# A change to a kernel

A Trainium2 kernel in raw Bass. Each change is traced through the code before it is run; then its result is given, and at the end why.

## The kernel

This version passes the check below. Parts that the changes do not touch are left out, as marked.

~~~python
import concourse.bass as bass
from concourse import mybir
from contextlib import ExitStack
def audio_tower_program(nc, x_t, conv_wr, conv_wi, phases, in_w, in_b, a_w, b_w, b_b, c_w, c_b, d_w, d_b,
                        ln_w, ln_b, out_w, out_b, w_gat, att_src, att_dst, b_gat, gamma, beta,
                        w1, b1, w2, b2, edges, out):
    fp32, bf16 = mybir.dt.float32, mybir.dt.bfloat16
    u32, i32 = mybir.dt.uint32, mybir.dt.int32
    ALU, ACT, AX = mybir.AluOpType, mybir.ActivationFunctionType, mybir.AxisListType
    ds = bass.ds
    P = 128
    B, T, C, H = 16, 735, 64, 128
    TAPS = 16
    TP = 736
    M = B * T
    MP = B * TP
    NB = MP // P
    XC = 750 * B
    CH = 512
    NC = MP // CH
    HEADS, EXPERTS = 4, 4
    F = HEADS * EXPERTS
    ROW = HEADS + F
    SLOTS = 40
    NE = edges.shape[1] * P // 2
    ET = NE // P
    ITERS = 64
    TI = ET // ITERS
    STEPS = 2 * TP // ITERS
    SC = STEPS * B
    GR, GS = 4, TI // 4
    FAR = float(1 << 23)
# ... lines 33 to 40 left out
    with ctx:
        def sb(name, shape, dt=fp32):
            return ctx.enter_context(nc.sbuf_tensor(name, shape, dt))
        def sem(name):
            return ctx.enter_context(nc.semaphore(name))
        XT = sb("XT", [P, XC])
        X = sb("X", [P, MP])
        HS = sb("HS", [P, B + MP])
        src_ids = sb("src_ids", [P, ET], mybir.dt.uint16)
        dst_lohi = sb("dst_lohi", [P, ET + 8, 2], bf16)
        ranks = sb("ranks", [P, ET])
        rows = sb("rows", [P, NB, ROW])
# ... lines 53 to 71 left out
        wr = sb("wr", [P, TAPS // 2, P])
        wi = sb("wi", [P, TAPS // 2, C])
# ... lines 74 to 76 left out
        inw = sb("inw", [P, H])
        aw, bw, cw, dw = [sb(n, [P, 2, H]) for n in ("aw", "bw", "cw", "dw")]
        cols = sb("cols", [P, 16])
        brow = sb("brow", [1, 2 * H])
        outw = sb("outw", [P, P])
        wgat = sb("wgat", [P, F])
# ... lines 83 to 87 left out
        ident = sb("ident", [P, P])
        ident_b = sb("ident_b", [P, P], bf16)
        before = sb("before", [P, P])
        ones_row = sb("ones_row", [1, CH])
        mean64 = sb("mean64", [P, P])
        mean128 = sb("mean128", [P, P])
        eps_col = sb("eps_col", [P, 1])
        onehot = sb("onehot", [P, 8, 2, P], bf16)
        onehot_T = sb("onehot_T", [P, 4, P])
        earlier = sb("earlier", [P, 2, P], bf16)
        counts = sb("counts", [P, 2, P])
        junk = sb("junk", [P, 2, P], bf16)
        rank = sb("rank", [P, TI])
        over = sb("over", [P, GS])
# ... lines 102 to 114 stand in the diff
        window = sb("window", [P, 1])
        degree = sb("degree", [P, 2])
        degrees = sb("degrees", [P, 2, NB])
# ... lines 118 to 149 left out
        bank = [ctx.enter_context(nc.psum_tensor(f"bank{k}", [P, 512], fp32)) for k in range(8)]
        IN_B, C_B, D_B, LN_W, LN_B, OUT_B, B1, CD_B = 0, 1, 3, 5, 7, 9, 10, 14
        ATT_S, ATT_D, BGAT, GAMMA, BETA = range(5)
        s_par = sem("params_loaded")
        s_edge = sem("edges_loaded")
        s_x = [sem(f"x_loaded{k}") for k in range(2)]
        s_const = sem("constants_made")
# ... lines 157 to 161 left out
        s_prep = sem("edges_prepared")
        s_oh = sem("onehot_ready")
        s_tr = sem("onehot_transposed")
        s_te = sem("onehot_T_copied")
        s_pair = sem("pairs_ready")
        s_early = sem("earlier_ready")
        s_rps = sem("rank_products_ready")
        s_cnt = sem("counts_updated")
        s_cc = sem("counts_copied")
        s_rk = sem("ranks_ready")
        s_ix = sem("slot_indices_ready")
        s_sc = [sem(f"scattered{g}") for g in range(GR)]
        s_bx = sem("scan_input_ready")
        s_pre = sem("scan_product_ready")
        s_h = sem("state_ready")
# ... lines 177 to 186 left out
        class Steps:
            def __init__(self, eng, sem):
                self.eng, self.sem, self.n, self.off, self.loops = eng, sem, 0, None, []
            def did(self, ins):
                ins.then_inc(self.sem, 1)
                self.n += 1
                return ins
            def last(self):
                self.eng.wait_ge(self.sem, self.n if self.off is None else self.off + self.n)
            def link(self, ins):
                self.did(ins)
                self.last()
            def enter(self, off, per):
                self.loops.append((self.off, per, self.n))
                self.off = off
            def leave(self, times):
                self.off, per, at = self.loops.pop()
                assert self.n - at == per, (self.n - at, per)
                self.n = at + times * per
        names = {}
        def ev(name):
# ... lines 208 to 226 stand in the diff
            sp.dma_start(XT[0:C, :], x_t).then_inc(s_x[0], 16)
            sp.dma_start(XT[C:P, 0:XC - B], x_t[:, B:XC]).then_inc(s_x[1], 16)
            sp.wait_ge(s_ix, 4 * ITERS)
            for g in range(GR):
                sp.wait_ge(s_sc[g], ITERS * GS * 16)
# ... lines 232 to 250 left out
            sp.wait_ge(s_parked, 16 * NC)
# ... lines 252 to 267 left out
        def _(pool):
# ... lines 269 to 272 left out
            link.last()
            link.link(pool.memset(XT[C:P, XC - B:XC], 0.0))
            link.did(pool.memset(ident[:, :], 0.0))
# ... lines 276 to 286 stand in the diff
            link.did(pool.memset(mean128[:, :], 1.0 / H))
            link.did(pool.memset(eps_col[:, :], EPS))
            link.did(pool.memset(dst_lohi[:, ET:ET + 8, :], 200.0))
# ... lines 290 to 293 left out
                                        base=0, pattern=[[-1, P]], channel_multiplier=1))
            link.did(pool.affine_select(out=before[:, :], in_=before[:, :], compare_op=ALU.is_gt, fill=0.0,
# ... lines 296 to 302 stand in the diff
            pool.reg_mov(none, 0)
            pool.wait_ge(s_ell0, 16)
            with pool.Fori(0, ITERS) as i:
                for g in range(GR):
                    pool.wait_ge(s_ix, i * GR + (g + 1))
                    pool.reg_add(last_slot, none, MP * SLOTS - 1)
                    for u in range(g * GS, g * GS + GS):
                        pool.indirect_dma_start(ell, bass.IndirectOffsetOnAxis(ap=slot_ix[:, u:u + 1], axis=0),
                                                src_st[:, u:u + 1], None, bounds_check=last_slot,
                                                oob_is_err=False).then_inc(s_sc[g], 16)
# ... lines 313 to 315 left out
            pool.wait_ge(ev("gat_kept"), NC + 1)
# ... lines 317 to 328 left out
                        pool.inc_swdge_sem([done], [16 * PAIR], mode="add")
# ... lines 330 to 340 left out
            with pool.If(rounds > 1):
# ... lines 342 to 344 left out
                with pool.Fori(1, rounds) as r:
# ... lines 346 to 348 left out
                    with pool.Fori(0, RG) as g:
# ... lines 350 to 355 left out
                        pool.wait_ge(s_round_sc, GS * 16)
                        pool.inc_swdge_sem([s_round_sc], [GS * 16], mode="sub")
                        pool.sem_inc(s_round_put, 1)
                    with pool.Fori(0, NB) as b:
# ... lines 360 to 368 left out
                        pool.wait_ge(s_round_ga, SLOTS * 16)
                        pool.inc_swdge_sem([s_round_ga], [SLOTS * 16], mode="sub")
                        pool.sem_inc(s_round_rows, 1)
        @block.scalar
        def _(act):
            def col(v):
                return v.rearrange("(n o) -> n o", o=1)
            def bc(v, n):
# ... lines 377 to 382 stand in the diff
                     (w1s[0:C, :, :], w1), (w2s[:, :, :], w2),
                     (aw[:, :, :], a_w), (bw[:, :, :], b_w), (cw[:, :, :], c_w), (dw[:, :, :], d_w),
# ... lines 385 to 451 stand in the diff
                    act.wait_ge(ev("hidden_product"), c * 4 + (q + 1))
                    act.activation(hid[:, q, :], bank[q][:, :], ACT.Gelu, bias=cols[:, B1 + q:B1 + q + 1])\
                       .then_inc(ev("hidden_ready"), 1)
                act.wait_ge(s_parked, c * 16)
                for q in range(4):
                    act.wait_ge(ev("expert_product"), c * 4 + (q + 1))
                    act.activation(out_stage[:, q * EXPERTS * C:(q + 1) * EXPERTS * C], bank[4 + q][:, 0:EXPERTS * C],
                                   ACT.Copy).then_inc(ev("expert_kept"), 1)
                act.wait_ge(ev("expert_kept"), c * 4 + 4)
# ... lines 461 to 470 left out
            act.activation(gm[:, 1, :], gm[:, 0, :], ACT.Sqrt, bias=eps_col[:, :]).then_inc(ev("gate_root"), 1)
# ... lines 472 to 474 left out
        def _(dve):
            me = Steps(dve, s_dve)
            link, did = me.link, me.did
            TAU = 6.283185307179586
            dve.wait_ge(s_par, 16 * NPAR)
# ... lines 480 to 491 left out
            dve.wait_ge(s_weff, 2)
            cos = trig[:, 0, :].unsqueeze(2).to_broadcast([P, TAPS // 2, C])
# ... lines 494 to 499 stand in the diff
            QI = X[:, 4 * ET:5 * ET].bitcast(i32)
            def divide(n, by, half):
# ... lines 502 to 518 left out
            divide(Nn, P, 0.5)
            link(dve.tensor_copy(dst_lohi[:, 0:ET, 0], R))
# ... lines 521 to 540 stand in the diff
                                  in1=dst_lohi[:, ds(t, 1), :].rearrange("p a b -> p (a b)").unsqueeze(2)
                                  .to_broadcast([P, 2, P]), op=ALU.is_equal).then_inc(s_oh, 1)
# ... lines 543 to 623 stand in the diff
            did(dve.tensor_copy(block_degree[:, :], degrees[:, 1, :]))
            link(dve.tensor_reduce(out=degree[:, 0:1], in_=degrees[:, 1, :], axis=AX.X, op=ALU.max))
# ... lines 626 to 634 left out
            dve.wait_ge(ev("gat_kept"), NC)
# ... lines 636 to 799 left out
            for p in range(PIECES):
                part = back[p].rearrange("p (n e c) -> p n e c", e=EXPERTS, c=C)
# ... lines 802 to 808 left out
                dve.tensor_tensor(out=h1[:, n0:n0 + PN, :], in0=h1[:, n0:n0 + PN, :], in1=part[:, :, 0, :],
                                  op=ALU.add).then_inc(ev("out_ready"), 1)
# ... lines 811 to 922 stand in the diff
                    pe.wait_ge(ev("hidden_ready"), c * EXPERTS + e)
                    mm(bank[e][:, :], w1s[:, e, :], XT[:, ds(c * CH, CH)], start=True, stop=True)\
# ... lines 925 to 930 stand in the diff
                           start=True, stop=False)
                        last = mm(bank[4 + q][:, e * C:(e + 1) * C], ones_row[:, 0:P],
                                  b2row[:, e * C:(e + 1) * C], start=False, stop=True)
                    last.then_inc(ev("expert_product"), 1)
# ... lines 935 to 940 left out
    P = 128
# ... lines 942 to 975 left out
~~~

## The check

Each version is built for the chip and then run in the instruction-level simulator with its race detector on. The run must end, and the outputs must be finite and agree with the reference within bounds. A version can fail by a data race, a semaphore race, a deadlock, NaN or inf, wrong values, a read of memory that it has not written, or a refusal by the build. The simulator fills memory that was never written with NaN and refuses most reads of bytes that still belong to an earlier tile.

## Change 1, to the kernel above

~~~diff
--- before.py
+++ after.py
@@ -102,13 +102,12 @@
         slot_f = sb("slot_f", [P, GS])
         slot_ix = sb("slot_ix", [P, TI], u32)
         src_st = sb("src_st", [P, TI], u32)
-        s_a = sb("s_a", [P, CH])
-        s_b = sb("s_b", [P, CH])
-        s_c = sb("s_c", [P, CH])
-        s_d = sb("s_d", [P, CH])
+        space = sb("space", [P, 4 * CH])
+        s_a, s_b, s_c, n_b, n_c = [space[:, k * SC:(k + 1) * SC] for k in range(5)]
+        turned_in = [space[:, k * CH:(k + 1) * CH] for k in range(2)]
         EL = sb("EL", [P, 2, SLOTS], u32)
         FILL = HS[:, 2 * ET:2 * ET + MP * SLOTS // P].bitcast(u32)
-        CONSTS = 21
+        CONSTS = 18
         ATT_STEPS = 15
         RG = ET // GS
         MAX_ROUNDS = -(-ET * P // SLOTS)
@@ -208,19 +207,24 @@
             if name not in names:
                 names[name] = sem(name)
             return names[name]
-        for n in ("conv_ready", "y_ready", "s1_mean", "s1_square", "s1_var", "s1_root", "s1_norm", "s1_in",
-                  "x1_ready"):
+        for n in ("conv_ready", "y_ready", "s1_mean", "s1_centered", "s1_square", "s1_var", "s1_root", "s1_norm",
+                  "s1_in", "x1_ready"):
             ev(n)
         for l in range(2):
-            for n in ("mix", "sum", "mean", "square", "var", "root", "norm"):
+            for n in ("mix", "sum", "mean", "centered", "square", "var", "root", "norm"):
                 ev(f"l{l}_{n}")
-        for n in ("o_product", "h1_ready", "h1_turned", "h1_kept", "o_mean", "o_square", "o_var", "o_root",
-                  "xn_ready", "xn_kept", "gat_product", "gat_kept"):
+        for n in ("o_product", "h1_ready", "o_mean", "o_centered", "o_square", "o_var", "o_root", "xn_ready",
+                  "xn_staged", "gat_product", "gat_kept", "h1_staged", "h1_turned", "h1_kept"):
             ev(n)
         for n in ("hidden_product", "hidden_ready", "expert_product", "expert_kept", "gate_ready",
                   "gate_root", "gate_var", "gate_arg", "gate_exp", "out_ready"):
             ev(n)
-        NPAR = 26
+        NPAR = 28
+        S1 = dict(P_mean=10, V_centered=10, A_y=8, A_square=11, P_var=13, A_root=24, V_recip=26, V_norm=27,
+                  P_in=29, A_x1=29)
+        MIX = dict(P_mix=23, V_sum=23, P_mean=25, V_centered=25, A_square=26, P_var=28, A_root=28, V_recip=30,
+                   V_norm=31)
+        OUT = dict(P_out=1, V_h1=1, P_mean=3, V_centered=3, A_square=4, P_var=6, A_root=24, V_recip=26, V_xn=27)
         @block.sync
         def _(sp):
             sp.dma_start(HS[:, 0:2 * ET].bitcast(i32), edges).then_inc(s_edge, 16)
@@ -276,11 +280,8 @@
             link.did(pool.memset(before[:, :], 1.0))
             link.did(pool.memset(ones_row[:, :], 1.0))
             link.did(pool.memset(mean64[:, :], 0.0))
-            link.did(pool.memset(wr[:, :, C:P], 0.0))
-            link.did(pool.memset(outw[:, C:P], 0.0))
-            link.did(pool.memset(cols[:, OUT_B:OUT_B + 1], 0.0))
             link.last()
-            link.link(pool.memset(mean64[0:C, 0:C], 1.0 / C))
+            link.link(pool.memset(mean64[0:C, :], 1.0 / C))
             link.link(pool.memset(inw[C:P, :], 0.0))
             link.link(pool.memset(wgat[C:P, :], 0.0))
             link.link(pool.memset(w1s[C:P, :, :], 0.0))
@@ -296,7 +297,7 @@
                                         base=0, pattern=[[1, P]], channel_multiplier=-1))
             link.last()
             link.did(pool.tensor_copy(ident_b[:, :], ident[:, :]))
-            link.did(pool.memset(s_d[:, :], 0.0))
+            link.did(pool.memset(space[:, :], 0.0))
             none = pool.alloc_register("none")
             last_slot = pool.alloc_register("last_slot")
             last_row = pool.alloc_register("last_row")
@@ -377,6 +378,8 @@
                 return v.rearrange("(o n) -> o n", o=1).to_broadcast([n, v.shape[0]])
             loads = [(wr[:, :, 0:C], conv_wr), (wi[:, :, :], conv_wi), (ph[:, :], phases), (inw[0:C, :], in_w),
                      (cols[:, IN_B:IN_B + 1], col(in_b)), (outw[:, 0:C], out_w),
+                     (outw[:, C:P], out_w), (cols[0:C, OUT_B:OUT_B + 1], col(out_b)),
+                     (cols[C:P, OUT_B:OUT_B + 1], col(out_b)),
                      (wgat[0:C, :], w_gat), (brow[:, :], b_b), (b2row[:, :], b2),
                      (cols[:, C_B:C_B + 2], c_b), (cols[:, D_B:D_B + 2], d_b), (cols[:, LN_W:LN_W + 2], ln_w),
                      (cols[:, LN_B:LN_B + 2], ln_b), (cols[:, B1:B1 + 4], b1),
@@ -385,67 +388,99 @@
                      (vecs[:, ATT_S, :], bc(att_src, P)), (vecs[:, ATT_D, :], bc(att_dst, P)),
                      (vecs[:, BGAT, :], bc(b_gat, P)), (vecs[:, GAMMA, :], bc(gamma, P)),
                      (vecs[:, BETA, :], bc(beta, P))]
-            assert len(loads) == NPAR - 1
+            assert len(loads) == NPAR
             for dst, src in loads:
                 act.dma_start(dst, src).then_inc(s_par, 16)
-            act.wait_ge(s_const, CONSTS)
-            act.dma_start(cols[0:C, OUT_B:OUT_B + 1], col(out_b)).then_inc(s_par, 16)
             act.wait_ge(s_weff, 1)
             act.activation(trig[:, 0:2, :], trig[:, 2:4, :], ACT.Sin).then_inc(s_weff, 1)
             act.wait_ge(s_const, CONSTS)
-            def s1(c):
-                act.wait_ge(ev("conv_ready"), c + 1)
-                act.activation(XT[:, ds(c * CH, CH)], bank[5][:, :], ACT.Copy).then_inc(ev("y_ready"), 1)
-                act.wait_ge(ev("s1_var"), c + 1)
-                act.activation(s_c[:, :], bank[7][:, :], ACT.Sqrt, bias=eps_col[:, :]).then_inc(ev("s1_root"), 1)
-                act.wait_ge(ev("s1_in"), c + 1)
-                act.activation(X[:, ds(c * CH, CH)], bank[0][:, :], ACT.Identity, bias=cols[:, IN_B:IN_B + 1])\
-                    .then_inc(ev("x1_ready"), 1)
+            def s1(c, j):
+                if j == S1["A_y"]:
+                    act.wait_ge(ev("conv_ready"), c + 1)
+                    act.activation(XT[:, ds(c * SC, SC)], bank[3][:, 0:SC], ACT.Copy).then_inc(ev("y_ready"), 1)
+                if j == S1["A_square"]:
+                    act.wait_ge(ev("s1_centered"), c + 1)
+                    act.activation(s_b, s_a, ACT.Square).then_inc(ev("s1_square"), 1)
+                if j == S1["A_root"]:
+                    act.wait_ge(ev("s1_var"), c + 1)
+                    act.activation(s_c, bank[3][:, 0:SC], ACT.Sqrt, bias=eps_col[:, :]).then_inc(ev("s1_root"), 1)
+                if j == S1["A_x1"]:
+                    act.wait_ge(ev("s1_in"), c + 1)
+                    act.activation(X[:, ds(c * SC, SC)], bank[3][:, 0:SC], ACT.Identity,
+                                   bias=cols[:, IN_B:IN_B + 1]).then_inc(ev("x1_ready"), 1)
+            def mix(l, c, j):
+                if j == MIX["A_square"]:
+                    act.wait_ge(ev(f"l{l}_centered"), c + 1)
+                    act.activation(n_b, X[:, ds(c * SC, SC)], ACT.Square).then_inc(ev(f"l{l}_square"), 1)
+                if j == MIX["A_root"]:
+                    act.wait_ge(ev(f"l{l}_var"), c + 1)
+                    act.activation(n_c, bank[0][:, 0:SC], ACT.Sqrt, bias=eps_col[:, :])\
+                       .then_inc(ev(f"l{l}_root"), 1)
+            def output(c, j):
+                if j == OUT["A_square"]:
+                    act.wait_ge(ev("o_centered"), c + 1)
+                    act.activation(s_b, s_a, ACT.Square).then_inc(ev("o_square"), 1)
+                if j == OUT["A_root"]:
+                    act.wait_ge(ev("o_var"), c + 1)
+                    act.activation(s_c, bank[3][:, 0:SC], ACT.Sqrt, bias=eps_col[:, :]).then_inc(ev("o_root"), 1)
             act.wait_ge(s_prep, 1)
-            with act.Fori(0, NC) as c:
-                s1(c)
+            for j in range(TI):
+                s1(0, j)
             def onehot_copy(k):
-                act.activation(onehot_T[:, k % 4, :], bank[2 + k % 2][:, :].bitcast(bf16)[:, 0:P],
+                act.activation(onehot_T[:, k % 4, :], bank[2][:, :].bitcast(bf16)[:, 0:P],
                                ACT.Copy).then_inc(s_te, 1)
             def count_copy(k):
                 act.activation(counts[:, k % 2, :], bank[1][:, 0:P], ACT.Copy).then_inc(s_cc, 1)
-            for l in range(2):
-                if l == 0:
-                    act.wait_ge(s_cnt, 1)
-                    count_copy(0)
-                    for k in range(2):
-                        act.wait_ge(s_tr, k + 1)
-                        onehot_copy(k)
-                with act.Fori(l * 32, l * 32 + 32) as i:
-                    col0 = act.snap(i * SC + (B - l * MP))
-                    for j in range(TI):
-                        if j < STEPS:
-                            act.wait_ge(s_pre, i * STEPS + (j + 1))
-                            act.activation(HS[:, ds(col0 + j * B, B)], bank[0][:, j * B:j * B + B], ACT.Tanh)\
-                               .then_inc(s_h, 1)
-                        act.wait_ge(s_tr, i * TI + (j + 3))
-                        onehot_copy(j + 2)
-                        act.wait_ge(s_cnt, i * TI + (j + 2))
-                        count_copy(j + 1)
-                def root(c):
-                    act.wait_ge(ev(f"l{l}_var"), c + 1)
-                    act.activation(s_c[:, :], bank[7][:, :], ACT.Sqrt, bias=eps_col[:, :])\
-                       .then_inc(ev(f"l{l}_root"), 1)
-                with act.Fori(0, NC) as c:
-                    root(c)
-                    if l == 1:
-                        act.wait_ge(ev("h1_turned"), c + 1)
-                        act.activation(X[:, ds(c * (4 * C), 4 * C)].rearrange("p (q c) -> p q c", q=4),
-                                       bank[5][:, :].rearrange("p (q c) -> p q c", q=4)[:, :, 0:C], ACT.Copy)\
-                           .then_inc(ev("h1_kept"), 1)
-                        act.wait_ge(ev("o_var"), c + 1)
-                        act.activation(s_c[:, :], bank[7][:, :], ACT.Sqrt, bias=eps_col[:, :])\
-                           .then_inc(ev("o_root"), 1)
-                        act.wait_ge(ev("xn_ready"), c + 1)
-                        act.activation(XT[:, ds(c * CH, CH)], s_d[:, :], ACT.Copy).then_inc(ev("xn_kept"), 1)
+            act.wait_ge(s_cnt, 1)
+            count_copy(0)
+            for k in range(2):
+                act.wait_ge(s_tr, k + 1)
+                onehot_copy(k)
+            def iteration(l, i, beside):
+                col0 = i * SC + (B - l * MP)
+                if not isinstance(i, int):
+                    col0 = act.snap(col0)
+                for j in range(TI):
+                    if j < STEPS:
+                        act.wait_ge(s_pre, i * STEPS + (j + 1))
+                        act.activation(HS[:, ds(col0 + j * B, B)], bank[0][:, j * B:j * B + B], ACT.Tanh)\
+                           .then_inc(s_h, 1)
+                    act.wait_ge(s_tr, i * TI + (j + 3))
+                    onehot_copy(j + 2)
+                    act.wait_ge(s_cnt, i * TI + (j + 2))
+                    count_copy(j + 1)
+                    mix(l, i - 32 * l, j)
+                    if beside and l == 0:
+                        s1(i + 1, j)
+                    if beside and l == 1:
+                        output(i - 33, j)
+            with act.Fori(0, 31) as i:
+                iteration(0, i, True)
+            iteration(0, 31, False)
+            iteration(1, 32, False)
+            with act.Fori(33, 64) as i:
+                iteration(1, i, True)
+            for j in range(TI):
+                output(31, j)
+            def stage_xn(c, k):
+                act.activation(turned_in[k], XT[:, ds(c * CH, CH)], ACT.Copy).then_inc(ev("xn_staged"), 1)
+            act.wait_ge(ev("xn_ready"), 32)
+            stage_xn(0, 0)
+            stage_xn(1, 1)
+            with act.Fori(1, NC // 2) as i:
+                for k in range(2):
+                    act.wait_ge(ev("gat_product"), i * 2 + (k - 1))
+                    stage_xn(i * 2 + k, k)
+            act.wait_ge(ev("gat_product"), NC - 2)
+            stage_xn(NC - 1, 0)
             act.wait_ge(ev("gat_kept"), NC + 1)
             act.dma_start(table.rearrange("(b p) f -> p b f", p=P), rows[:, :, :]).then_inc(s_tab, 16)
             with act.Fori(0, NC) as c:
+                act.activation(turned_in[0], XT[:, ds(c * CH, CH)], ACT.Copy).then_inc(ev("h1_staged"), 1)
+                act.wait_ge(ev("h1_turned"), c + 1)
+                act.activation(X[:, ds(c * (4 * C), 4 * C)].rearrange("p (q c) -> p q c", q=4),
+                               bank[4][:, :].rearrange("p (q c) -> p q c", q=4)[:, :, C:P], ACT.Copy)\
+                   .then_inc(ev("h1_kept"), 1)
                 for q in range(4):
                     act.wait_ge(s_arg, c * 4 + (q + 1))
                     act.activation(pexp[:, :], parg[:, :], ACT.Exp).then_inc(s_exp, 1)
@@ -494,6 +529,7 @@
             sin = trig[:, 1, :].unsqueeze(2).to_broadcast([P, TAPS // 2, C])
             did(dve.tensor_tensor(out=wr[:, :, 0:C], in0=wr[:, :, 0:C], in1=cos, op=ALU.mult))
             link(dve.tensor_tensor(out=wi[:, :, :], in0=wi[:, :, :], in1=sin, op=ALU.mult))
+            link(dve.tensor_tensor(out=wr[:, :, C:P], in0=wr[:, :, 0:C], in1=wi[:, :, :], op=ALU.subtract))
             dve.tensor_tensor(out=wr[:, :, 0:C], in0=wr[:, :, 0:C], in1=wi[:, :, :], op=ALU.subtract).then_inc(s_weff, 1)
             dve.wait_ge(s_edge, 16)
             Nn, Q, R, Z = [X[:, k * ET:(k + 1) * ET] for k in range(4)]
@@ -521,20 +557,56 @@
             did(dve.tensor_copy(dst_lohi[:, 0:ET, 1], Q))
             me.last()
             dve.memset(HS[:, 0:B], 0.0).then_inc(s_prep, 1)
+            def s1(c, j):
+                if j == S1["V_centered"]:
+                    dve.wait_ge(ev("s1_mean"), c + 1)
+                    dve.tensor_tensor(out=s_a, in0=XT[:, ds(c * SC, SC)], in1=bank[3][:, 0:SC],
+                                      op=ALU.subtract).then_inc(ev("s1_centered"), 1)
+                if j == S1["V_recip"]:
+                    dve.wait_ge(ev("s1_root"), c + 1)
+                    did(dve.reciprocal(s_c, s_c))
+                if j == S1["V_norm"]:
+                    me.last()
+                    dve.tensor_tensor(out=s_b, in0=s_a, in1=s_c, op=ALU.mult).then_inc(ev("s1_norm"), 1)
+            def mix(l, c, j):
+                chunk = X[:, ds(c * SC, SC)]
+                if j == MIX["V_sum"]:
+                    dve.wait_ge(ev(f"l{l}_mix"), c + 1)
+                    dve.scalar_tensor_tensor(out=chunk, in0=bank[0][:, 0:SC], scalar=cols[:, CD_B + l:CD_B + l + 1],
+                                             in1=chunk, op0=ALU.add, op1=ALU.add).then_inc(ev(f"l{l}_sum"), 1)
+                if j == MIX["V_centered"]:
+                    dve.wait_ge(ev(f"l{l}_mean"), c + 1)
+                    dve.tensor_tensor(out=chunk, in0=chunk, in1=bank[0][:, 0:SC], op=ALU.subtract)\
+                       .then_inc(ev(f"l{l}_centered"), 1)
+                if j == MIX["V_recip"]:
+                    dve.wait_ge(ev(f"l{l}_root"), c + 1)
+                    did(dve.reciprocal(n_c, n_c))
+                if j == MIX["V_norm"]:
+                    me.last()
+                    link(dve.tensor_tensor(out=chunk, in0=chunk, in1=n_c, op=ALU.mult))
+                    dve.tensor_scalar(chunk, chunk, cols[:, LN_W + l:LN_W + l + 1],
+                                      cols[:, LN_B + l:LN_B + l + 1], ALU.mult, ALU.add)\
+                       .then_inc(ev(f"l{l}_norm"), 1)
+            def output(c, j):
+                if j == OUT["V_h1"]:
+                    dve.wait_ge(ev("o_product"), c + 1)
+                    y = XT[:, ds(c * SC, SC)]
+                    dve.scalar_tensor_tensor(out=y, in0=bank[3][:, 0:SC], scalar=cols[:, OUT_B:OUT_B + 1], in1=y,
+                                             op0=ALU.add, op1=ALU.add).then_inc(ev("h1_ready"), 1)
+                if j == OUT["V_centered"]:
+                    dve.wait_ge(ev("o_mean"), c + 1)
+                    dve.tensor_tensor(out=s_a, in0=XT[:, ds(c * SC, SC)], in1=bank[3][:, 0:SC],
+                                      op=ALU.subtract).then_inc(ev("o_centered"), 1)
+                if j == OUT["V_recip"]:
+                    dve.wait_ge(ev("o_root"), c + 1)
+                    did(dve.reciprocal(s_c, s_c))
+                if j == OUT["V_xn"]:
+                    me.last()
+                    dve.tensor_tensor(out=XT[0:C, ds(c * SC, SC)], in0=s_a[0:C, :], in1=s_c[0:C, :], op=ALU.mult)\
+                       .then_inc(ev("xn_ready"), 1)
             dve.wait_ge(s_const, CONSTS)
-            with dve.Fori(0, NC) as c:
-                me.enter(c * 2, 2)
-                dve.wait_ge(ev("y_ready"), c + 1)
-                dve.wait_ge(ev("s1_mean"), c + 1)
-                link(dve.tensor_tensor(out=s_a[:, :], in0=XT[:, ds(c * CH, CH)], in1=bank[6][:, :],
-                                       op=ALU.subtract))
-                dve.tensor_tensor(out=s_b[:, :], in0=s_a[:, :], in1=s_a[:, :], op=ALU.mult)\
-                   .then_inc(ev("s1_square"), 1)
-                dve.wait_ge(ev("s1_root"), c + 1)
-                link(dve.reciprocal(s_c[:, :], s_c[:, :]))
-                dve.tensor_tensor(out=s_b[:, :], in0=s_a[:, :], in1=s_c[:, :], op=ALU.mult)\
-                   .then_inc(ev("s1_norm"), 1)
-            me.leave(NC)
+            for j in range(TI):
+                s1(0, j)
             def make_onehot(t, k):
                 dve.tensor_tensor(out=onehot[:, k % 8, :, :],
                                   in0=iota[:, :].unsqueeze(1).to_broadcast([P, 2, P]),
@@ -543,81 +615,64 @@
             def keep_earlier(k):
                 dve.tensor_tensor(out=earlier[:, k % 2, :], in0=bank[4 + k % 2][:, 0:P],
                                   in1=before[:, :], op=ALU.mult).then_inc(s_early, 1)
-            for l in range(2):
-                if l == 0:
-                    for k in range(3):
-                        make_onehot(k, k)
-                    dve.wait_ge(s_pair, 1)
-                    keep_earlier(0)
-                with dve.Fori(l * 32, l * 32 + 32) as i:
-                    me.enter((i - l * 32) * (4 * GR + 1), 4 * GR + 1)
-                    for j in range(TI):
-                        dve.wait_ge(s_cnt, i * TI + (j + 1))
-                        make_onehot(i * TI + (j + 3), j + 3)
-                        dve.wait_ge(s_pair, i * TI + (j + 2))
-                        keep_earlier(j + 1)
-                        dve.wait_ge(s_rps, i * TI + (j + 1))
-                        dve.tensor_tensor_reduce(out=junk[:, j % 2, :], in0=bank[6 + j % 2][:, 0:P],
-                                                 in1=onehot[:, j % 8, 1, :], scale=1.0, scalar=0.0,
-                                                 op0=ALU.mult, op1=ALU.add, accum_out=rank[:, j:j + 1])\
-                           .then_inc(s_rk, 1)
-                        if j % GS == GS - 1:
-                            g = j // GS
-                            part = slice(g * GS, g * GS + GS)
-                            dve.wait_ge(s_rk, i * TI + (j + 1))
-                            dve.wait_ge(s_sc[g], i * (GS * 16))
-                            did(dve.tensor_scalar(over[:, :], rank[:, part], float(SLOTS), FAR, ALU.is_ge, ALU.mult))
-                            lohi = dst_lohi[:, ds(i * TI + g * GS, GS), :]
-                            link(dve.scalar_tensor_tensor(out=slot_f[:, :], in0=lohi[:, :, 1], scalar=float(P),
-                                                          in1=lohi[:, :, 0], op0=ALU.mult, op1=ALU.add))
-                            did(dve.scalar_tensor_tensor(out=slot_f[:, :], in0=slot_f[:, :],
-                                                         scalar=float(SLOTS), in1=rank[:, part],
-                                                         op0=ALU.mult, op1=ALU.add))
-                            link(dve.tensor_scalar(src_st[:, part], src_ids[:, ds(i * TI + g * GS, GS)], 1.0, None, ALU.mult))
-                            dve.tensor_tensor(out=slot_ix[:, part], in0=slot_f[:, :], in1=over[:, :], op=ALU.add)\
-                               .then_inc(s_ix, 1)
-                    link(dve.tensor_scalar(ranks[:, ds(i * TI, TI)], rank[:, :], 1.0, None, ALU.mult))
-                me.leave(32)
-                with dve.Fori(0, NC) as c:
-                    me.enter(c * (3 if l == 0 else 8), 3 if l == 0 else 8)
-                    chunk = X[:, ds(c * CH, CH)]
-                    dve.wait_ge(ev(f"l{l}_mix"), c + 1)
-                    dve.scalar_tensor_tensor(out=s_b[:, :], in0=bank[0][:, :], scalar=cols[:, CD_B + l:CD_B + l + 1],
-                                             in1=chunk, op0=ALU.add, op1=ALU.add).then_inc(ev(f"l{l}_sum"), 1)
-                    dve.wait_ge(ev(f"l{l}_mean"), c + 1)
-                    link(dve.tensor_tensor(out=s_a[:, :], in0=s_b[:, :], in1=bank[6][:, :], op=ALU.subtract))
-                    dve.tensor_tensor(out=s_b[:, :], in0=s_a[:, :], in1=s_a[:, :], op=ALU.mult)\
-                       .then_inc(ev(f"l{l}_square"), 1)
-                    dve.wait_ge(ev(f"l{l}_root"), c + 1)
-                    link(dve.reciprocal(s_c[:, :], s_c[:, :]))
-                    link(dve.tensor_tensor(out=s_a[:, :], in0=s_a[:, :], in1=s_c[:, :], op=ALU.mult))
-                    dve.tensor_scalar(chunk, s_a[:, :], cols[:, LN_W + l:LN_W + l + 1],
-                                      cols[:, LN_B + l:LN_B + l + 1], ALU.mult, ALU.add)\
-                       .then_inc(ev(f"l{l}_norm"), 1)
-                    if l == 1:
-                        y = XT[:, ds(c * CH, CH)]
-                        dve.wait_ge(ev("o_product"), c + 1)
-                        dve.scalar_tensor_tensor(out=s_b[:, :], in0=bank[0][:, :],
-                                                 scalar=cols[:, OUT_B:OUT_B + 1], in1=y,
-                                                 op0=ALU.add, op1=ALU.add).then_inc(ev("h1_ready"), 1)
-                        dve.wait_ge(ev("o_mean"), c + 1)
-                        link(dve.tensor_tensor(out=s_a[:, :], in0=s_b[:, :], in1=bank[6][:, :],
-                                               op=ALU.subtract))
-                        dve.wait_ge(ev("h1_turned"), c + 1)
-                        dve.tensor_tensor(out=s_b[:, :], in0=s_a[:, :], in1=s_a[:, :], op=ALU.mult)\
-                           .then_inc(ev("o_square"), 1)
-                        dve.wait_ge(ev("o_root"), c + 1)
-                        link(dve.reciprocal(s_c[:, :], s_c[:, :]))
-                        dve.tensor_tensor(out=s_d[:, :], in0=s_a[:, :], in1=s_c[:, :], op=ALU.mult)\
-                           .then_inc(ev("xn_ready"), 1)
-                        dve.wait_ge(ev("gat_product"), c + 1)
-                        for q in range(3):
-                            did(dve.tensor_scalar(rows[:, ds(c * 4 + q, 1), HEADS:ROW].rearrange("p a f -> p (a f)"),
-                                                  bank[4][:, q * F:(q + 1) * F], 1.0, None, ALU.mult))
-                        dve.tensor_scalar(rows[:, ds(c * 4 + 3, 1), HEADS:ROW].rearrange("p a f -> p (a f)"),
-                                          bank[4][:, 3 * F:4 * F], 1.0, None, ALU.mult).then_inc(ev("gat_kept"), 1)
-                        dve.wait_ge(ev("xn_kept"), c + 1)
-                me.leave(NC)
+            for k in range(3):
+                make_onehot(k, k)
+            dve.wait_ge(s_pair, 1)
+            keep_earlier(0)
+            def iteration(l, i, beside):
+                for j in range(TI):
+                    dve.wait_ge(s_cnt, i * TI + (j + 1))
+                    make_onehot(i * TI + (j + 3), j + 3)
+                    dve.wait_ge(s_pair, i * TI + (j + 2))
+                    keep_earlier(j + 1)
+                    dve.wait_ge(s_rps, i * TI + (j + 1))
+                    dve.tensor_tensor_reduce(out=junk[:, j % 2, :], in0=bank[6 + j % 2][:, 0:P],
+                                             in1=onehot[:, j % 8, 1, :], scale=1.0, scalar=0.0,
+                                             op0=ALU.mult, op1=ALU.add, accum_out=rank[:, j:j + 1])\
+                       .then_inc(s_rk, 1)
+                    if j % GS == GS - 1:
+                        g = j // GS
+                        part = slice(g * GS, g * GS + GS)
+                        dve.wait_ge(s_rk, i * TI + (j + 1))
+                        dve.wait_ge(s_sc[g], i * (GS * 16))
+                        did(dve.tensor_scalar(over[:, :], rank[:, part], float(SLOTS), FAR, ALU.is_ge, ALU.mult))
+                        lohi = dst_lohi[:, ds(i * TI + g * GS, GS), :]
+                        link(dve.scalar_tensor_tensor(out=slot_f[:, :], in0=lohi[:, :, 1], scalar=float(P),
+                                                      in1=lohi[:, :, 0], op0=ALU.mult, op1=ALU.add))
+                        did(dve.scalar_tensor_tensor(out=slot_f[:, :], in0=slot_f[:, :],
+                                                     scalar=float(SLOTS), in1=rank[:, part],
+                                                     op0=ALU.mult, op1=ALU.add))
+                        link(dve.tensor_scalar(src_st[:, part], src_ids[:, ds(i * TI + g * GS, GS)], 1.0, None, ALU.mult))
+                        dve.tensor_tensor(out=slot_ix[:, part], in0=slot_f[:, :], in1=over[:, :], op=ALU.add)\
+                           .then_inc(s_ix, 1)
+                    mix(l, i - 32 * l, j)
+                    if beside and l == 0:
+                        s1(i + 1, j)
+                    if beside and l == 1:
+                        output(i - 33, j)
+                link(dve.tensor_scalar(ranks[:, ds(i * TI, TI)], rank[:, :], 1.0, None, ALU.mult))
+            STAGED = 4 * GR + 1 + 2 + 1
+            with dve.Fori(0, 31) as i:
+                me.enter(i * STAGED, STAGED)
+                iteration(0, i, True)
+            me.leave(31)
+            iteration(0, 31, False)
+            iteration(1, 32, False)
+            with dve.Fori(33, 64) as i:
+                me.enter((i - 33) * STAGED, STAGED)
+                iteration(1, i, True)
+            me.leave(31)
+            for j in range(TI):
+                output(31, j)
+            def keep_h(c, k):
+                dve.wait_ge(ev("gat_product"), c + 1)
+                dve.tensor_scalar(rows[:, ds(c * 4, 4), HEADS:ROW],
+                                  bank[4 + k][:, 0:4 * F].rearrange("p (q f) -> p q f", f=F), 1.0, None, ALU.mult)\
+                   .then_inc(ev("gat_kept"), 1)
+            with dve.Fori(0, NC // 2) as i:
+                for k in range(2):
+                    keep_h(i * 2 + k, k)
+            keep_h(NC - 1, 0)
             did(dve.memset(window[:, :], 0.0))
             dve.tensor_copy(degrees[:, 0, :], bank[1][:, 0:NB]).then_inc(s_deg, 1)
             dve.wait_ge(s_deg, 2)
@@ -811,112 +866,129 @@
         @block.tensor
         def _(pe):
             mm = nc.tensor.matmul
-            def conv(c):
-                for j in range(TAPS // 2):
-                    last = mm(bank[5][:, :], wr[:, j, :], XT[:, ds(c * CH + 2 * j * B, CH)],
-                              start=(j == 0), stop=(j == TAPS // 2 - 1))
-                last.then_inc(ev("conv_ready"), 1)
+            def s1(c, j):
+                at3 = bank[3][:, 0:SC]
+                if j < TAPS // 2:
+                    if j == 0:
+                        pe.wait_ge(ev("x1_ready"), c)
+                    ins = mm(at3, wr[:, j, :], XT[:, ds(c * SC + 2 * j * B, SC)],
+                             start=(j == 0), stop=(j == TAPS // 2 - 1))
+                    if j == TAPS // 2 - 1:
+                        ins.then_inc(ev("conv_ready"), 1)
+                if j == S1["P_mean"]:
+                    pe.wait_ge(ev("y_ready"), c + 1)
+                    mm(at3, mean64[:, :], XT[:, ds(c * SC, SC)], start=True, stop=True).then_inc(ev("s1_mean"), 1)
+                if j == S1["P_var"]:
+                    pe.wait_ge(ev("s1_square"), c + 1)
+                    mm(at3, mean64[:, :], s_b, start=True, stop=True).then_inc(ev("s1_var"), 1)
+                if j == S1["P_in"]:
+                    pe.wait_ge(ev("s1_norm"), c + 1)
+                    mm(at3, inw[:, :], s_b, start=True, stop=True).then_inc(ev("s1_in"), 1)
+            def mix(l, c, j):
+                at0 = bank[0][:, 0:SC]
+                if j == MIX["P_mix"]:
+                    pe.wait_ge(s_h, c * STEPS + (l * TP + STEPS))
+                    mm(at0, cw[:, l, :], HS[:, ds(c * SC + B, SC)], start=True, stop=False)
+                    mm(at0, dw[:, l, :], X[:, ds(c * SC, SC)], start=False, stop=True).then_inc(ev(f"l{l}_mix"), 1)
+                if j == MIX["P_mean"]:
+                    pe.wait_ge(ev(f"l{l}_sum"), c + 1)
+                    mm(at0, mean128[:, :], X[:, ds(c * SC, SC)], start=True, stop=True)\
+                        .then_inc(ev(f"l{l}_mean"), 1)
+                if j == MIX["P_var"]:
+                    pe.wait_ge(ev(f"l{l}_square"), c + 1)
+                    mm(at0, mean128[:, :], n_b, start=True, stop=True).then_inc(ev(f"l{l}_var"), 1)
+            def output(c, j):
+                at3 = bank[3][:, 0:SC]
+                if j == OUT["P_out"]:
+                    pe.wait_ge(ev("xn_ready"), c)
+                    pe.wait_ge(ev("l1_norm"), c + 1)
+                    mm(at3, outw[:, :], X[:, ds(c * SC, SC)], start=True, stop=True).then_inc(ev("o_product"), 1)
+                if j == OUT["P_mean"]:
+                    pe.wait_ge(ev("h1_ready"), c + 1)
+                    mm(at3, mean64[:, :], XT[:, ds(c * SC, SC)], start=True, stop=True).then_inc(ev("o_mean"), 1)
+                if j == OUT["P_var"]:
+                    pe.wait_ge(ev("o_square"), c + 1)
+                    mm(at3, mean64[:, :], s_b, start=True, stop=True).then_inc(ev("o_var"), 1)
+            pe.wait_ge(s_const, CONSTS)
+            mm(bank[1][:, 0:P], space[0:1, 0:P], ones_row[:, 0:P], start=True, stop=True).then_inc(s_cnt, 1)
             pe.wait_ge(s_x[0], 16)
             pe.wait_ge(s_x[1], 16)
             pe.wait_ge(s_weff, 3)
-            pe.wait_ge(s_const, CONSTS)
-            conv(0)
-            def s1(c, more):
-                pe.wait_ge(ev("y_ready"), c + 1)
-                mm(bank[6][:, :], mean64[:, :], XT[:, ds(c * CH, CH)], start=True, stop=True)\
-                    .then_inc(ev("s1_mean"), 1)
-                if more:
-                    conv(c + 1)
-                pe.wait_ge(ev("s1_square"), c + 1)
-                mm(bank[7][:, :], mean64[:, :], s_b[:, :], start=True, stop=True).then_inc(ev("s1_var"), 1)
-                pe.wait_ge(ev("s1_norm"), c + 1)
-                pe.wait_ge(ev("x1_ready"), c)
-                mm(bank[0][:, :], inw[:, :], s_b[:, :], start=True, stop=True).then_inc(ev("s1_in"), 1)
-            with pe.Fori(0, NC - 1) as c:
-                s1(c, True)
-            s1(NC - 1, False)
-            pe.wait_ge(ev("x1_ready"), NC)
+            for j in range(TI):
+                s1(0, j)
             def turn(k):
-                nc.tensor.transpose(bank[2 + k % 2][:, :].bitcast(bf16)[:, 0:P],
+                nc.tensor.transpose(bank[2][:, :].bitcast(bf16)[:, 0:P],
                                     onehot[:, k % 8, 0, :], ident_b[:, :]).then_inc(s_tr, 1)
             def pairs(k):
                 mm(bank[4 + k % 2][:, 0:P], onehot_T[:, k % 4, :], onehot_T[:, k % 4, :],
                    start=True, stop=True).then_inc(s_pair, 1)
-            for l in range(2):
+            pe.wait_ge(s_oh, 1)
+            turn(0)
+            pe.wait_ge(s_te, 1)
+            pairs(0)
+            pe.wait_ge(s_oh, 2)
+            turn(1)
+            def iteration(l, i, beside):
+                c = i - 32 * l
                 if l == 0:
-                    pe.wait_ge(s_prep, 1)
-                    mm(bank[1][:, 0:P], s_d[0:1, 0:P],
-                       ones_row[:, 0:P], start=True, stop=True).then_inc(s_cnt, 1)
-                    for k in range(2):
-                        pe.wait_ge(s_oh, k + 1)
-                        turn(k)
-                    pe.wait_ge(s_te, 1)
-                    pairs(0)
-                with pe.Fori(l * 32, l * 32 + 32) as i:
-                    pe.wait_ge(s_h, i * STEPS)
-                    mm(bank[0][:, 0:SC], bw[:, l, :], X[:, ds(i * SC - l * MP, SC)], start=True, stop=False)
-                    mm(bank[0][:, 0:SC], brow[:, l * H:(l + 1) * H], ones_row[:, 0:SC], start=False, stop=True)
-                    col0 = pe.snap(i * SC - l * MP)
-                    for j in range(TI):
-                        if j < STEPS:
-                            if j:
-                                pe.wait_ge(s_h, i * STEPS + j)
-                            mm(bank[0][:, j * B:j * B + B], aw[:, l, :], HS[:, ds(col0 + j * B, B)],
-                               start=False, stop=True, skip_group_check=True).then_inc(s_pre, 1)
-                        pe.wait_ge(s_oh, i * TI + (j + 3))
-                        turn(j + 2)
-                        pe.wait_ge(s_te, i * TI + (j + 2))
-                        pairs(j + 1)
-                        pe.wait_ge(s_early, i * TI + (j + 1))
-                        pe.wait_ge(s_cc, i * TI + (j + 1))
-                        r = bank[6 + j % 2][:, 0:P]
-                        mm(r, onehot_T[:, j % 4, :], counts[:, j % 2, :], start=True, stop=False)
-                        mm(r, earlier[:, j % 2, :], onehot[:, j % 8, 1, :], start=False, stop=True)\
-                            .then_inc(s_rps, 1)
-                        mm(bank[1][:, 0:P], onehot[:, j % 8, 0, :], onehot[:, j % 8, 1, :],
-                           start=False, stop=True, skip_group_check=True).then_inc(s_cnt, 1)
-                pe.wait_ge(s_h, (l + 1) * TP)
-                pe.wait_ge(s_rk, (l + 1) * 32 * TI)
-                pe.wait_ge(s_early, (l + 1) * 32 * TI + 1)
-                pe.wait_ge(s_te, (l + 1) * 32 * TI + 2)
-                def layer(c):
-                    pe.wait_ge(ev(f"l{l}_norm"), c)
-                    if l == 1:
-                        pe.wait_ge(ev("h1_ready"), c)
-                    mm(bank[0][:, :], cw[:, l, :], HS[:, ds(c * CH + B, CH)], start=True, stop=False)
-                    mm(bank[0][:, :], dw[:, l, :], X[:, ds(c * CH, CH)], start=False, stop=True)\
-                        .then_inc(ev(f"l{l}_mix"), 1)
-                    pe.wait_ge(ev(f"l{l}_sum"), c + 1)
-                    mm(bank[6][:, :], mean128[:, :], s_b[:, :], start=True, stop=True)\
-                        .then_inc(ev(f"l{l}_mean"), 1)
-                    pe.wait_ge(ev(f"l{l}_square"), c + 1)
-                    mm(bank[7][:, :], mean128[:, :], s_b[:, :], start=True, stop=True).then_inc(ev(f"l{l}_var"), 1)
-                with pe.Fori(0, NC) as c:
-                    layer(c)
-                    if l == 1:
-                        pe.wait_ge(ev("l1_norm"), c + 1)
-                        mm(bank[0][:, :], outw[:, :], X[:, ds(c * CH, CH)], start=True, stop=True)\
-                            .then_inc(ev("o_product"), 1)
-                        pe.wait_ge(ev("h1_ready"), c + 1)
-                        mm(bank[6][:, :], mean64[:, :], s_b[:, :], start=True, stop=True)\
-                            .then_inc(ev("o_mean"), 1)
-                        pe.wait_ge(ev("h1_kept"), c)
-                        for q in range(4):
-                            last = nc.tensor.transpose(bank[5][:, q * P:(q + 1) * P], s_b[:, q * P:(q + 1) * P],
-                                                       ident[:, :])
-                        last.then_inc(ev("h1_turned"), 1)
-                        pe.wait_ge(ev("o_square"), c + 1)
-                        mm(bank[7][:, :], mean64[:, :], s_b[:, :], start=True, stop=True)\
-                            .then_inc(ev("o_var"), 1)
-                        pe.wait_ge(ev("xn_ready"), c + 1)
-                        pe.wait_ge(ev("gat_kept"), c)
-                        for q in range(4):
-                            last = mm(bank[4][:, q * F:(q + 1) * F], s_d[:, q * P:(q + 1) * P], wgat[:, :],
-                                      start=True, stop=True)
-                        last.then_inc(ev("gat_product"), 1)
+                    pe.wait_ge(ev("x1_ready"), c + 1)
+                    pe.wait_ge(ev("l0_root"), c)
+                elif isinstance(i, int):
+                    pe.wait_ge(ev("l0_norm"), 32)
+                else:
+                    pe.wait_ge(ev("l1_root"), c)
+                mm(bank[0][:, 0:SC], bw[:, l, :], X[:, ds(c * SC, SC)], start=True, stop=False)
+                mm(bank[0][:, 0:SC], brow[:, l * H:(l + 1) * H], ones_row[:, 0:SC], start=False, stop=True)
+                col0 = c * SC if isinstance(i, int) else pe.snap(c * SC)
+                for j in range(TI):
+                    if j < STEPS:
+                        if j:
+                            pe.wait_ge(s_h, i * STEPS + j)
+                        mm(bank[0][:, j * B:j * B + B], aw[:, l, :], HS[:, ds(col0 + j * B, B)],
+                           start=False, stop=True, skip_group_check=True).then_inc(s_pre, 1)
+                    mix(l, c, j)
+                    if beside and l == 0:
+                        s1(i + 1, j)
+                    if beside and l == 1:
+                        output(i - 33, j)
+                    pe.wait_ge(s_te, i * TI + (j + 2))
+                    pairs(j + 1)
+                    pe.wait_ge(s_oh, i * TI + (j + 3))
+                    turn(j + 2)
+                    pe.wait_ge(s_early, i * TI + (j + 1))
+                    pe.wait_ge(s_cc, i * TI + (j + 1))
+                    r = bank[6 + j % 2][:, 0:P]
+                    mm(r, onehot_T[:, j % 4, :], counts[:, j % 2, :], start=True, stop=False)
+                    mm(r, earlier[:, j % 2, :], onehot[:, j % 8, 1, :], start=False, stop=True)\
+                        .then_inc(s_rps, 1)
+                    mm(bank[1][:, 0:P], onehot[:, j % 8, 0, :], onehot[:, j % 8, 1, :],
+                       start=False, stop=True, skip_group_check=True).then_inc(s_cnt, 1)
+            with pe.Fori(0, 31) as i:
+                iteration(0, i, True)
+            iteration(0, 31, False)
+            iteration(1, 32, False)
+            with pe.Fori(33, 64) as i:
+                iteration(1, i, True)
+            for j in range(TI):
+                output(31, j)
+            def gat(c, k):
+                pe.wait_ge(ev("xn_staged"), c + 1)
+                for q in range(4):
+                    last = mm(bank[4 + k][:, q * F:(q + 1) * F], turned_in[k][:, q * P:(q + 1) * P], wgat[:, :],
+                              start=True, stop=True)
+                last.then_inc(ev("gat_product"), 1)
+            pe.wait_ge(s_early, ITERS * TI + 1)
+            gat(0, 0)
+            gat(1, 1)
+            with pe.Fori(1, NC // 2) as i:
+                for k in range(2):
+                    pe.wait_ge(ev("gat_kept"), i * 2 + (k - 1))
+                    gat(i * 2 + k, k)
+            pe.wait_ge(ev("gat_kept"), NC - 2)
+            gat(NC - 1, 0)
             pe.wait_ge(s_deg, 1)
             pe.wait_ge(s_rk, ITERS * TI)
-            pe.wait_ge(ev("xn_kept"), NC)
+            pe.wait_ge(s_te, ITERS * TI + 2)
             pe.wait_ge(ev("gat_kept"), NC + 1)
             with pe.Fori(0, NC) as c:
                 for e in range(EXPERTS):
@@ -925,6 +997,12 @@
                         .then_inc(ev("hidden_product"), 1)
                 pe.wait_ge(ev("hidden_ready"), c * EXPERTS + EXPERTS)
                 pe.wait_ge(ev("expert_kept"), c * 4)
+                pe.wait_ge(ev("h1_staged"), c + 1)
+                for q in range(4):
+                    last = nc.tensor.transpose(bank[4][:, q * P:(q + 1) * P], turned_in[0][:, q * P:(q + 1) * P],
+                                               ident[:, :])
+                last.then_inc(ev("h1_turned"), 1)
+                pe.wait_ge(ev("h1_kept"), c + 1)
                 for q in range(4):
                     for e in range(EXPERTS):
                         mm(bank[4 + q][:, e * C:(e + 1) * C], hid[:, e, q * P:(q + 1) * P], w2s[:, e, :],
~~~

### Trace

1. Hunks in order.
 - Buffers: `s_a..s_d` become `space` [128,2048] with five 368-wide views and two 512-wide `turned_in` views. CONSTS goes from 21 to 18.
 - Events: `*_centered`, `xn_staged` and `h1_staged` are new, `xn_kept` is gone, NPAR is 28, and the tables S1/MIX/OUT appear.
 - Pool: three memsets are dropped, `mean64[0:C, :]` is widened, and all of `space` is zeroed.
 - ACT: loads are doubled into the upper halves. The s1, mix and output stages move beside the rank loop, followed by xn staging and h1 staging inside the expert loop.
 - - DVE: one more `wr` subtraction, stages by j, and `keep_h` into `rows`.
 - PE: conv and norms use bank 3, mix uses bank 0, turns use only bank 2, gat uses banks 4/5, and the h1 transposes go into bank 4 in the expert loop.

2. Sizes. B=16 and TP=736 give MP=11776, NC=23, STEPS=23, SC=368. MIX reaches j=31, and the k%8 slots need TI to be a multiple of 8. `X[:, 4*ET:5*ET]` bounds ET at 2355, so TI=32 and GS=8. The views end at 5*368=1840, below 2048. Per partition, `space` holds the same 8192 bytes as the four old buffers.

3. Constants and loads. Three `link.did` calls disappear, and 21-3=18. The old list held 25 loads; three more make 28, equal to NPAR, and the separate `out_b` DMA is gone. Are the once-zeroed bytes written? `wr[:, :, C:P]` is written by the new DVE `link`, which completes before `s_weff` reaches 3. `outw[:, C:P]` and `cols[C:P, OUT_B]` come from DMAs that `dve.wait_ge(s_par, 16 * NPAR)` covers. All three have a writer.

4. Meaning of the doubled halves. Conv now puts y on both halves. `mean64` has nonzero rows only at 0:64, so every output partition gets the mean of the lower 64. `inw`, `wgat` and `w1s` have zero upper rows. `V_xn` writes `XT[0:C]` only, which leaves h1 in `XT[C:P]`; the later copy takes columns `C:P` of the transpose. The values are consistent.

5. In-place conv. Chunk c reads XT from c*368 up to c*368+224+368, and ACT overwrites only c*368..+368 after `conv_ready`. Chunk c+1 starts beyond that. The last read ends at 31*368+592=12000=XC, in bounds.

6. Bank 2 now has a single buffer. Could `turn(j+2)` overwrite an uncopied turn? Before it PE executes `pe.wait_ge(s_te, i * TI + (j + 2))`, which covers copies 0..j+1. At i=0, j=0 that is s_te>=2, from the two prologue copies. The prologue puts `s_te` 1 between turns 0 and 1. The reuse is ordered.

7. Bank 0 between scan and mix. `P_mix` at j=23 waits for s_h 23*(c+1) plus the layer offset, so all 23 Tanh reads are done. `V_sum`, `P_mean` and `V_centered` chain through l_mix, l_sum and l_mean. `P_var` waits for the square, which follows `centered`. The next iteration's `bw` product waits for `l0_root` c or `l1_root` c, and i=32 waits for `l0_norm` 32. HS at j=0 is covered by the previous P_mix wait; at i=0, `x1_ready` 1 follows ACT's `s_prep` wait. No overlap.

8. Can the staged steps block one another? ACT and DVE run step-j extras after PE step j, so a PE wait must name an extra from a step no later than j-1.
 - S1: mean 10 after y 8, var 13 after square 11, in 29 after norm 27.
 - MIX: mean 25 after sum 23, var 28 after square 26.
 - OUT: mean 3 after h1 1, var 6 after square 4, and P_out at 1 needs the previous iteration's norm at 31.
 ACT square 11 needs V 10, and DVE step 10 needs nothing later from ACT. The rank loop proceeds at first, middle (i=16: mix 16, s1 17) and last trips. Output(30) runs at i=63 and output(31) follows.

9. Step counts on DVE. Each group has four did/link calls, so 16, plus one for ranks, two in mix and one in s1 or output: 20. STAGED = 16+1+2+1 = 20, so the assertion in `leave` holds for both loops.

10. Gat pipeline. Stage c waits for gat_product c-1: in the loop `i * 2 + (k - 1)`, i=1, k=0 gives 1, and the last waits for 21. PE waits for gat_kept by the same numbers. `turned_in` overlaps `s_a`, `s_b` and `s_c`, but `xn_ready` 32 ends their use. Banks 4/5 are released by s_early 2049 = ITERS*TI+1. DVE keeps 22 chunks in its loop and then chunk 22. These counts meet.

11. The expert loop, first trip c=0. ACT issues the copy into `turned_in[0]` (h1_staged=1), then executes `act.wait_ge(ev("h1_turned"), c + 1)`, needing h1_turned>=1. Only after that come the `s_arg` waits and the Gelu that increments `hidden_ready`, after `act.wait_ge(ev("hidden_product"), c * 4 + (q + 1))`.
 On PE, trip c=0 issues the hidden products for e=0..3, each e behind `pe.wait_ge(ev("hidden_ready"), c * EXPERTS + e)`. For e=0 that is 0 and passes; for e=1 it is hidden_ready>=1. After that loop stands `pe.wait_ge(ev("hidden_ready"), c * EXPERTS + EXPERTS)`, needing 4, then `expert_kept` 0, then `h1_staged` 1, and only then the transposes with `last.then_inc(ev("h1_turned"), 1)`.
 Could h1_turned be raised before hidden_ready? Its only printed increment stands after the wait for hidden_ready 4. Could hidden_ready be raised before h1_turned? Its only printed increment stands behind ACT's wait for h1_turned 1, on the same instruction stream.
 With hidden_ready at 0, PE stops at e=1. ACT stops at h1_turned 0. Each waits on a later instruction of the other, on every schedule. The old ACT loop had no h1_turned wait there; its transposes ran in the layer loop.

12. Remaining places. Bank 4 at c=0 would be free by `gat_kept` NC+1, and the X target width 23*256=5888 fits. DVE lines ahead of the one that reads h1 are left out. They do not bear on step 11, since they raise neither event of the cycle in any printed line.

13. Weighing. Everything up to the rank, scan and gat phases closes by counts and waits. The cycle between `h1_turned` and `hidden_ready` is met at the first trip of the expert loop and depends on no timing. No race or wrong value was found ahead of it. The forecast is that the run stops there: ACT waits for the transposes, and PE waits for the Gelu results.

Verdict before the run: it deadlocks (chance of passing: 3 in 100).

### Result

The version deadlocked.

~~~text
DeadlockException: Deadlock detected!
simulate(): machine quiescent with 11 timeline(s) still parked — deadlock:
  Core 0: ACT waits for PE, PE waits for ACT.
  The program has branches, so an instruction said to be still to come may never run.
  Core 0: ACT is stuck at I-7041 (FusedRegOps, just before kernel.py:481): h1_turned (Sem192) is 0 and must be >= 1. PE I-6913 (Matmult, kernel.py:1002) would add 1, but comes 11 instructions after I-6894, where PE is stuck.
  Core 0: PE is stuck at I-6894 (Matmult, kernel.py:996): hidden_ready (Sem195) is 0 and must be >= 1. ACT I-2410 (Activation, kernel.py:488) would add 1, but comes 5 instructions after I-7041, where ACT is stuck; 3 more instructions would add to it.
  Core 0: SP is stuck at I-6967 (FusedRegOps, just before kernel.py:242): rows_used (Sem146) is 0 and must be >= 1. DVE I-4430 (TensorCopy, kernel.py:757) would add 1, but comes 12 instructions after I-4400, where DVE is stuck; 1 more instruction would add to it.
  Core 0: DVE is stuck at I-4400 (TensorTensor, kernel.py:737): exp_ready (Sem148) is 0 and must be >= 1. ACT I-2408 (Activation, kernel.py:486) would add 1, but comes 3 instructions after I-7041, where ACT is stuck; 4 more instructions would add to it.
  Core 0: PL is stuck at I-6976 (FusedRegOps, just bef
~~~

## Trying a fix

Step 11 found this fault: ACT's `h1_turned` wait (0, needs 1) precedes the Gelu, while PE's `hidden_ready` wait (0, needs 1) precedes the transposes. A repair must let the Gelu results go first. SP and DVE merely wait behind ACT; the message is cut at PL.

~~~diff
--- before.py
+++ after.py
@@ -478,8 +478,4 @@
             with act.Fori(0, NC) as c:
                 act.activation(turned_in[0], XT[:, ds(c * CH, CH)], ACT.Copy).then_inc(ev("h1_staged"), 1)
-                act.wait_ge(ev("h1_turned"), c + 1)
-                act.activation(X[:, ds(c * (4 * C), 4 * C)].rearrange("p (q c) -> p q c", q=4),
-                               bank[4][:, :].rearrange("p (q c) -> p q c", q=4)[:, :, C:P], ACT.Copy)\
-                   .then_inc(ev("h1_kept"), 1)
                 for q in range(4):
                     act.wait_ge(s_arg, c * 4 + (q + 1))
@@ -488,4 +484,8 @@
                     act.activation(hid[:, q, :], bank[q][:, :], ACT.Gelu, bias=cols[:, B1 + q:B1 + q + 1])\
                        .then_inc(ev("hidden_ready"), 1)
+                act.wait_ge(ev("h1_turned"), c + 1)
+                act.activation(X[:, ds(c * (4 * C), 4 * C)].rearrange("p (q c) -> p q c", q=4),
+                               bank[4][:, :].rearrange("p (q c) -> p q c", q=4)[:, :, C:P], ACT.Copy)\
+                   .then_inc(ev("h1_kept"), 1)
                 act.wait_ge(s_parked, c * 16)
                 for q in range(4):
~~~

ACT now issues all four Gelus before it waits for the transposes, the order in which PE runs them. `h1_kept` still precedes the expert products into `bank[4]`, and the next write of `turned_in[0]` still follows `h1_turned`. No count or space changes. The remaining risk is a left-out DVE line that reads h1 in X early, or another fault behind the deadlock; the printed waits make both look unlikely. Chance of passing: 84 in 100.

The patched version passed the check.

The run confirms that the new ACT order removes the deadlock; the patched version was not run on a chip. The patch cures the fault and keeps all the work of the change. It gives up the chance for ACT to keep h1 before the Gelus. The h1 wait and copy could also stand after ACT's `s_parked` wait, ahead of its `expert_product` waits. The section's statement that a repair must let the Gelu results go first is too strong: PE's `expert_kept` and `h1_staged` waits and the transposes could instead stand ahead of the hidden products, which would raise `h1_turned` before PE waits for `hidden_ready`. The forecast's "unlikely" about h1 readers rested partly on left-out lines.

## Why change 1 failed

The deciding rule comes from the code: each engine meets its waits in its own program order, so two engines hang when each waits for an increment that stands behind the other's wait. Before the change the transposes and ACT's copy of h1 ran in the layer loop, so the increment of `h1_turned` that ACT waited for did not stand behind a wait for `hidden_ready`.

A chip would hang too, since the hang page of the Trainium skill names unsatisfiable semaphore waits as a cause.

The trace in hindsight. The forecast of a deadlock was right, by the right cause, and step 11 decided it. Recounted: SC 368, last conv read 12000, CONSTS 18, NPAR 28, STAGED 20, `s_early` 2049, gat waits 1 to 21. TI=32 in step 2 was inferred from printed bounds, because the definition of ET's inputs is not printed. The failing run reached the expert loop, so the waits checked in steps 6 to 10 did not block. The patched version's pass settles, for its order in the simulator, step 12's doubt about left-out DVE lines.

To carry over. When work is moved into another engine loop, write the waits and increments of every engine involved in program order, for the first trip and for any later trip whose counts differ. Check that no wait can be met only by an increment that stands, directly or through other engines, behind that same wait.
